# A change to a kernel

A Trainium2 kernel in raw Bass for eight cores. Each change is traced through the code before it is run; then its result is given, and at the end why.

## The inputs

From the reference program:

~~~python
kernel_name = 'mk_seq_preln_d1_jaxref_2048_b43df5'
~~~

The reference program's inputs, by name, type and shape, before any split over the cores:

~~~text
L0_attn_x: float32 [4, 4096, 2048]
L0_attn_Wq: float32 [2048, 2048]
L0_attn_bq: float32 [2048]
L0_attn_Wk: float32 [2048, 2048]
L0_attn_bk: float32 [2048]
L0_attn_Wv: float32 [2048, 2048]
L0_attn_bv: float32 [2048]
L0_attn_Wo: float32 [2048, 2048]
L0_attn_bo: float32 [2048]
L0_ffn_w_gate: float32 [8192, 2048]
L0_ffn_w_up: float32 [8192, 2048]
L0_ffn_w_down: float32 [2048, 8192]
~~~

## The kernel

This version passes the check below. Parts that the changes do not touch are left out, as marked.

~~~python
import numpy as np
from contextlib import ExitStack
import concourse.bass as bass
import concourse.mybir as mybir
from concourse.bass_utils import run_bass_kernel_spmd
F32 = mybir.dt.float32
BF16 = mybir.dt.bfloat16
FP8 = mybir.dt.float8e4
I32 = mybir.dt.int32
AF = mybir.ActivationFunctionType
ALU = mybir.AluOpType
AX = mybir.AxisListType
D = 2048
S = 4096
NH = 16
DH = 128
DF = 8192
OWN = 2048
NIC = D // 128
NW_OWN = OWN // 512
NW_KV = S // 512
NKB = S // 128
TWO_PI = 2.0 * np.pi
CH = float(np.round(TWO_PI * 2 ** 11) * 2.0 ** -11)
CM = float(np.round((TWO_PI - CH) * 2 ** 25) * 2.0 ** -25)
CL = float(np.round((TWO_PI - CH - CM) * 2 ** 39) * 2.0 ** -39)
CR = float(np.float32(TWO_PI - CH - CM - CL))
IH = float(np.float32(1.0 / TWO_PI))
IL = float(np.float32(1.0 / TWO_PI - IH))
PH = float(np.float32(np.pi / 2))
PM2 = float(np.float32(np.pi / 2 - PH))
PL2 = float(np.float32(np.pi / 2 - PH - PM2))
PIM = float(np.nextafter(np.float32(np.pi), np.float32(0.0)))
MAGIC = float(3 * 2 ** 51)
RND = float(3 * 2 ** 22)
SCALE = float(np.float32(1.0 / np.sqrt(128.0)))
class _RInst:
    __slots__ = ("incs",)
    def __init__(self):
        self.incs = []
    def then_inc(self, sem, val=1):
        self.incs.append((sem, val))
        return self
class Rec:
    FUSE = ("tensor_tensor", "tensor_scalar", "scalar_tensor_tensor", "tensor_copy",
            "tensor_reduce", "reciprocal", "memset", "activation")
    def __init__(self, name):
        self.name = name
        self.ops = []
        self.seen = {}
    def _op(self, meth, *a, **k):
        inst = _RInst()
        self.ops.append((meth, a, k, inst))
        return inst
    def __getattr__(self, meth):
        if meth.startswith("_") or meth in ("name", "ops", "seen", "replay"):
            raise AttributeError(meth)
        return lambda *a, **k: self._op(meth, *a, **k)
# ... lines 59 to 78 left out
    def __init__(self, h, name):
        self.h = h
        self.name = name
        self.v = 0
    def inc(self, inst, n=1):
        inst.then_inc(self.h, n)
        self.v += n
        return self.v
def build_program(upto=99):
    nc = bass.Bass("TRN2", target_bir_lowering=False)
    d_xkv = nc.dram_tensor("xkv", [S, D], F32, kind="ExternalInput")
    d_WqT = nc.dram_tensor("WqT", [D, D], F32, kind="ExternalInput")
    d_WkT = nc.dram_tensor("WkT", [D, D], F32, kind="ExternalInput")
    d_WvT = nc.dram_tensor("WvT", [D, D], F32, kind="ExternalInput")
    d_WoT = nc.dram_tensor("WoT", [D, D], F32, kind="ExternalInput")
    d_bqT = nc.dram_tensor("bqT", [128, NH], F32, kind="ExternalInput")
    d_bkT = nc.dram_tensor("bkT", [128, NH], F32, kind="ExternalInput")
    d_bqS = nc.dram_tensor("bqS", [128, NH], F32, kind="ExternalInput")
    d_bkS = nc.dram_tensor("bkS", [128, NH], F32, kind="ExternalInput")
    d_bvb = nc.dram_tensor("bvb", [128, D], F32, kind="ExternalInput")
    d_bob = nc.dram_tensor("bob", [128, D], F32, kind="ExternalInput")
    d_wgT = nc.dram_tensor("wgT", [D, DF], F32, kind="ExternalInput")
    d_wuT = nc.dram_tensor("wuT", [D, DF], F32, kind="ExternalInput")
    d_wdT = nc.dram_tensor("wdT", [DF, D], F32, kind="ExternalInput")
    d_qpos = nc.dram_tensor("qpos", [1, OWN], F32, kind="ExternalInput")
    d_pos = nc.dram_tensor("pos", [1, NKB + 128], F32, kind="ExternalInput")
    d_kpos = nc.dram_tensor("kpos", [128, NKB], F32, kind="ExternalInput")
    d_jcol = nc.dram_tensor("jcol", [128, 1], F32, kind="ExternalInput")
    d_sgn = nc.dram_tensor("sgn", [128, 1], F32, kind="ExternalInput")
    d_ident = nc.dram_tensor("ident", [128, 128], F32, kind="ExternalInput")
    d_out = nc.dram_tensor("out", [OWN, D], F32, kind="ExternalOutput")
    d_xlnkv = nc.dram_tensor("xlnkv", [S, D], BF16)
    d_qT = nc.dram_tensor("qTd", [D, OWN], BF16)
    d_kT = nc.dram_tensor("kTd", [D, S], BF16)
    d_v = nc.dram_tensor("vd", [NH, 128, NKB, 128], BF16)
    d_x1 = nc.dram_tensor("x1d", [OWN, D], F32)
    d_xint = nc.dram_tensor("xintd", [OWN, D], BF16)
    d_h = nc.dram_tensor("hd", [NW_OWN, DF // 512, 128, 2048], F32)
    d_wdt = nc.dram_tensor("wdtd", [4, 8, 128, 4096], FP8)
    Y = Rec("sync")
    T = Rec("tensor")
    V = Rec("vector")
    Sc = Rec("scalar")
    G = Rec("gpsimd")
    RECS = [Y, T, V, Sc, G]
    st = ExitStack()
    sems = []
    def mksem(name):
        s = Sem(st.enter_context(nc.semaphore(name)), name)
        sems.append(s)
        return s
    sT = mksem("sT")
    sV = mksem("sV")
    sS = mksem("sS")
    sG = mksem("sG")
    dm = {n: mksem("d_" + n) for n in
          ["misc", "x0", "x1", "xt0", "xt1", "w0", "st0", "st1", "q0", "q1",
           "kv0", "kv1", "c0", "c1", "h0", "h1", "o0", "o1", "p0", "p1",
           "g0", "g1", "u0", "u1", "dd0", "dd1", "wr0", "wr1", "wr2", "tn0",
           "tn1", "wa0", "wa1", "wb0", "wb1", "gx0", "gx1", "gs0", "gs1", "gi",
           "W0", "W1", "W2", "xl0", "xl1", "xl2", "ls0", "ls1", "bv", "bv1", "vs0", "vs1",
           "r0", "r1", "r2"] + [f"t{w}" for w in range(8)]}
    def wait(rec, *toks):
        for sem, val in toks:
            if val > rec.seen.get(sem.name, 0):
                rec.seen[sem.name] = val
                rec.wait_ge(sem.h, val)
    def barrier_all():
        for r in RECS:
            wait(r, *[(s, s.v) for s in sems])
    sb = lambda name, shape, dt: st.enter_context(nc.sbuf_tensor(name, shape, dt))
    g_ones_row = sb("g_ones_row", [1, 128], F32)
    g_ones_col = sb("g_ones_col", [128, 1], F32)
    g_ident = sb("g_ident", [128, 128], BF16)
    g_sxinv = sb("g_sxinv", [128, NW_OWN * 4], F32)
    g_rec127 = sb("g_rec127", [128, 1], F32)
    g_hamax = sb("g_hamax", [128, NW_OWN * 4], F32)
    wstats = {}
    for mi in range(3):
        wstats[mi] = (sb(f"p4a_swn{mi}", [128, 1], F32),
                      sb(f"p4a_tau{mi}", [128, 1], F32),
                      sb(f"p4a_ntau{mi}", [128, 1], F32))
    pA = st.enter_context(ExitStack())
    sbA = lambda name, shape, dt: pA.enter_context(nc.sbuf_tensor(name, shape, dt))
# ... lines 163 to 166 left out
    sb01 = lambda name, shape, dt: p01.enter_context(nc.sbuf_tensor(name, shape, dt))
# ... lines 168 to 179 left out
    big = [st.enter_context(nc.psum_tensor(f"big{i}", [128, 1024], F32)) for i in range(2)]
    pb = [big[i // 2][:, (i % 2) * 512:(i % 2 + 1) * 512] for i in range(4)]
    pb += [st.enter_context(nc.psum_tensor(f"pb{i}", [128, 512], F32))[:] for i in (4, 5)]
    prel = [(sT, 0)] * 8
    def vop(meth, *a, **k):
        wait(V, (sV, sV.v))
        return sV.inc(getattr(V, meth)(*a, **k))
    def sop(meth, *a, **k):
        wait(Sc, (sS, sS.v))
        return sS.inc(getattr(Sc, meth)(*a, **k))
    def gop(meth, *a, **k):
        wait(G, (sG, sG.v))
        return sG.inc(getattr(G, meth)(*a, **k))
    def top(meth, *a, **k):
        return sT.inc(getattr(T, meth)(*a, **k))
    gop("memset", g_ones_row[:], 1.0)
    gop("memset", g_ones_col[:], 1.0)
    gop("memset", g_onesb[:], 1.0)
    gop("memset", g_sel[:], 0.0)
    gop("memset", g_sel[:, 15:16], 1.0)
    gop("memset", g_Bd[:], 0.0)
    gop("memset", g_c10k[:], 10000.0)
    gop("memset", g_c127[:], 127.0)
    gop("memset", g_sxinv[:], 0.0)
    memtok = (sG, sG.v)
    with ExitStack() as p1:
        sb1 = lambda name, shape, dt: p1.enter_context(nc.sbuf_tensor(name, shape, dt))
        banks = pb + [p1.enter_context(nc.psum_tensor(f"p1b{i}", [128, 512], F32))[:]
                      for i in (6, 7)]
        xT = [sb1(f"p1_xT{w}", [128, NIC * 512], BF16) for w in range(NW_KV)]
        W0f, W1f, W2f = [sb1(f"p1_W{i}", [128, 4096], F32) for i in range(3)]
        R1 = sb1("p1_R1", [128, 6144], F32)
        bvt = sb1("p1_bv", [128, 512], F32)
        vo = [sb1(f"p1_vo{i}", [128, 512], BF16) for i in range(2)]
        lnS = sb1("p1_lnS", [128, 3 * 32], F32)
        wcol = sb1("p1_wcol", [128, 64], F32)
        wtot = sb1("p1_wtot", [128, 6], F32)
        wa_tot = sb1("p1_watot", [1, 1], F32)
        wat = [R1[:, 4096 + i * 1024:5120 + i * 1024] for i in range(2)]
        posr = W0f[0:1, 1792:1952]
        qposr = vo[0][0:1, 0:256].bitcast(F32)
        xsem = [dm["xl0"], dm["xl1"], dm["xl2"]]
        x7 = xT[7][:].bitcast(F32)
        xb = [R1[:, 0:2048], R1[:, 2048:4096], x7[:, 0:2048]]
        lnb = [R1[:, 4096:5120].bitcast(BF16), x7[:, 2048:3072].bitcast(BF16)]
        NEARLY = 24
        xslot = [b % 3 if b < NEARLY else b % 2 for b in range(NKB)]
        lslot = [b % 2 if b < NEARLY else 0 for b in range(NKB)]
        def x_load(b):
            xsem[xslot[b]].inc(Sc.dma_start(xb[xslot[b]], d_xkv.ap()[b * 128:(b + 1) * 128, :]),
                               16)
        def x_load_after(b):
            later = [c for c in range(b + 1, NKB) if xslot[c] == xslot[b]]
            if later:
                x_load(later[0])
        for b in range(3):
            x_load(b)
        for ap_d, t_s in [(d_jcol, g_jcol), (d_sgn, g_sgn), (d_bqT, g_bqT), (d_bkT, g_bkT),
                          (d_bqS, g_bqS), (d_bkS, g_bkS), (d_kpos, g_kpos)]:
            dm["misc"].inc(Y.dma_start(t_s[:], ap_d.ap()), 16)
        dm["misc"].inc(Y.dma_start(qposr, d_qpos.ap()[0:1, 0:128]), 16)
        bvsem = {0: dm["bv"], 1: dm["bv1"]}
        bvbuf = {0: R1[:, 5120:5632], 1: R1[:, 5632:6144], 2: bvt[:], 3: bvt[:]}
        def bv_load(g, *frees):
            wait(Y, *frees)
            bvsem[g % 2].inc(Y.dma_start(bvbuf[g], d_bvb.ap()[:, g * 512:(g + 1) * 512]), 16)
            return (bvsem[g % 2], bvsem[g % 2].v)
        bvtok = {g: bv_load(g) for g in range(2)}
        bvtok[2] = bv_load(2)
        misctok = (dm["misc"], dm["misc"].v)
        wld = [dm["W0"], dm["W1"], dm["W2"]]
        wtok = {}
        KQ = [(k, g) for k in ("k", "q") for g in range(8)]
        WV = [W0f, W1f, W2f, W1f]
        WSRC = {"v": d_WvT, "k": d_WkT, "q": d_WqT}
        wbuf = {("v", g): WV[g][:].bitcast(BF16) for g in range(4)}
        wsm = {("v", g): wld[(0, 1, 2, 1)[g]] for g in range(4)}
        for j, u in enumerate(KQ):
            o = ((j + 1) % 2) * 2048
            wbuf[u] = W0f[:, o:o + 2048].bitcast(BF16)
            wsm[u] = (wld[0], wld[2])[j % 2]
        def W_load(u, *frees):
            wait(G, *frees)
            cw = 512 if u[0] == "v" else 256
            for part in range(4):
                src = WSRC[u[0]].ap()[part * 512:(part + 1) * 512,
                                      u[1] * cw:(u[1] + 1) * cw].rearrange(
                    "(c p) o -> p c o", p=128)
                dst = wbuf[u][:, part * 4 * cw:(part + 1) * 4 * cw].rearrange(
                    "p (c o) -> p c o", c=4)
                wsm[u].inc(G.dma_start(dst, src), 16)
            wtok[u] = (wsm[u], wsm[u].v)
        W_load(("v", 0))
        W_load(("v", 1))
        dm["w0"].inc(G.dma_start(g_ident[:], d_ident.ap()), 16)
        identtok = (dm["w0"], dm["w0"].v)
        W_load(("v", 2))
        wait(V, memtok)
        vop("reciprocal", g_c127[:], g_c127[:])
        wait(T, (sV, sV.v), memtok)
        top("matmul", banks[7][:, 0:1], g_ones_row[:], g_c127[:], start=True, stop=True)
        wait(T, misctok)
        top("matmul", banks[6][:, 0:128], g_ones_row[:], qposr, start=True, stop=True)
        wait(V, (sT, sT.v), misctok)
        vop("tensor_copy", g_rec127[:], banks[7][:, 0:1])
        vop("tensor_scalar", g_mask2[:, 0:128], banks[6][:, 0:128], g_kpos[:, 0:1], None,
            ALU.is_ge)
        vop("tensor_scalar", g_mask2[:, 128:256], banks[6][:, 0:128], g_kpos[:, 4:5], None,
            ALU.is_ge)
        bankfree = {i: (sV, sV.v) for i in range(8)}
        lsem = [dm["ls0"], dm["ls1"]]
        lfree = [None, None]
        lntok = {}
        def ln_stats(b):
            sl = xslot[b]
            st3 = lnS[:, (b % 3) * 32:(b % 3 + 1) * 32]
            wait(V, (xsem[sl], xsem[sl].v))
            for i in range(4):
                sV.inc(V.bn_stats(st3[:, i * 6:(i + 1) * 6], xb[sl][:, i * 512:(i + 1) * 512]))
            vop("bn_aggr", st3[:, 24:26], st3[:, 0:24])
            vop("tensor_scalar", st3[:, 26:27], st3[:, 25:26], 1e-5, None, ALU.add)
            wait(Sc, (sV, sV.v))
            sop("activation", st3[:, 27:28], st3[:, 26:27], AF.Ln)
            sop("activation", st3[:, 28:29], st3[:, 27:28], AF.Exp, bias=0.0, scale=-0.5)
            return (sS, sS.v)
        def ln_norm(b, rtok):
            sl = xslot[b]
            so = lslot[b]
            st3 = lnS[:, (b % 3) * 32:(b % 3 + 1) * 32]
            wait(V, rtok)
            vop("scalar_tensor_tensor", st3[:, 29:30], st3[:, 24:25], -1.0, st3[:, 28:29],
                ALU.mult, ALU.mult)
            wait(Sc, (sV, sV.v))
            if lfree[so]:
                wait(Sc, lfree[so])
            sop("activation", lnb[so], xb[sl], AF.Identity, bias=st3[:, 29:30],
                scale=st3[:, 28:29])
            wait(Sc, (sS, sS.v))
            lsem[so].inc(Sc.dma_start(d_xlnkv.ap()[b * 128:(b + 1) * 128, :], lnb[so]), 16)
            lfree[so] = lntok[b] = (lsem[so], lsem[so].v)
            x_load_after(b)
        xttok = {}
        def xT_load(w):
            wait(Y, *[lntok[b] for b in range(4 * w, 4 * w + 4)])
            for ic in range(NIC):
                dm[f"t{w}"].inc(Y.dma_start(
                    xT[w][:, ic * 512:(ic + 1) * 512],
                    d_xlnkv.ap()[w * 512:(w + 1) * 512, ic * 128:(ic + 1) * 128],
                    transpose=True), 16)
            xttok[w] = (dm[f"t{w}"], dm[f"t{w}"].v)
        vsem = [dm["vs0"], dm["vs1"]]
        vfree = [None, None]
        nbank = [0]
        nvo = [0]
        vlast = {}
        def v_unit(b, g):
            w = b // 4
            bk = nbank[0] % 7
            nbank[0] += 1
            wb = wbuf[("v", g)]
            wait(T, wtok[("v", g)], xttok[w], bankfree[bk])
            for ic in range(NIC):
                m = T.matmul(banks[bk], xT[w][:, ic * 512 + (b % 4) * 128:
                                              ic * 512 + (b % 4 + 1) * 128],
                             wb[:, ic * 512:(ic + 1) * 512],
                             start=(ic == 0), stop=(ic == NIC - 1))
            sT.inc(m)
            vlast[g] = (sT, sT.v)
            e = nvo[0] % 2
            nvo[0] += 1
            wait(V, (sT, sT.v), bvtok[g])
            if vfree[e]:
                wait(V, vfree[e])
            sV.inc(V.tensor_tensor(vo[e][:], banks[bk], bvbuf[g], ALU.add))
            bankfree[bk] = (sV, sV.v)
            wait(Y, (sV, sV.v))
            vsem[e].inc(Y.dma_start(
                d_v.ap()[g * 4:(g + 1) * 4, :, b, :].rearrange("h p d -> p h d"),
                vo[e][:].rearrange("p (h d) -> p h d", h=4)), 16)
            vfree[e] = (vsem[e], vsem[e].v)
        VLAG = 8
        for b in range(NKB + VLAG):
            if b < NKB:
                rt = ln_stats(b)
            if b >= VLAG:
                for g in range(2):
                    v_unit(b - VLAG, g)
            if b < NKB:
                ln_norm(b, rt)
                if b % 4 == 3:
                    xT_load(b // 4)
        lnend = (sS, sS.v)
        W_load(("v", 3), vlast[1])
        W_load(("k", 0), vlast[0])
        items = []
        for mi, (wd, Rr, Cc) in enumerate([(d_wgT, D, DF), (d_wuT, D, DF), (d_wdT, DF, D)]):
            for ti in range(Rr // 128):
                for c in range(Cc // 1024):
                    items.append((mi, wd.ap()[ti * 128:(ti + 1) * 128, c * 1024:(c + 1) * 1024]))
        wsem = [dm["wb0"], dm["wb1"]]
        wfree = [(sV, sV.v)] * 2
        wi = [0]
        wpend = []
        def wa_load():
            k = wi[0]
            if k >= len(items):
                return
            wi[0] += 1
            sl = k % 2
            wait(Y, wfree[sl])
            wsem[sl].inc(Y.dma_start(wat[sl], items[k][1]), 16)
            wpend.append((k, (wsem[sl], wsem[sl].v)))
        def wa_reduce():
            if not wpend:
                return
            k, tok = wpend.pop(0)
            sl = k % 2
            j = k % 64
            if sl == 0:
                wait(V, tok, *([wcoltok[0]] if j == 0 and k else []))
                sV.inc(V.tensor_reduce(wcol[:, j // 2:j // 2 + 1], wat[sl], AX.X, ALU.add,
                                       apply_absolute_value=True))
                wfree[sl] = (sV, sV.v)
            else:
                wait(Sc, tok, *([wcoltok[0]] if j == 1 and k > 1 else []))
                sS.inc(Sc.activation(wat[sl], wat[sl], AF.Abs,
                                     accum_out=wcol[:, 32 + j // 2:33 + j // 2]))
                wfree[sl] = (sS, sS.v)
            if j == 63:
                wait(V, (sS, sS.v), (sV, sV.v))
                vop("tensor_reduce", wtot[:, k // 64:k // 64 + 1], wcol[:], AX.X, ALU.add)
                wcoltok[0] = (sV, sV.v)
            wa_load()
        wcoltok = [None]
        wa_n = [0]
        def wa_step():
            n = (wa_n[0] + 1) * 3 // 2 - wa_n[0] * 3 // 2
            wa_n[0] += 1
            for _ in range(n):
                wa_reduce()
        wa_load()
        wa_load()
        tt = [W0f[:, i * 320:(i + 1) * 320] for i in range(4)]
        tsm = W0f[:, 1280:1344]
        ttab = W0f[:, 1344:1664]
        tbase = W0f[:, 1664:1792]
        wait(Y, vlast[0])
        dm["misc"].inc(Y.dma_start(posr, d_pos.ap()), 16)
        postok = (dm["misc"], dm["misc"].v)
        hi, lo, w1, w2 = tt
        NT = NKB + 128
        def tables():
# ... lines 432 to 435 left out
            vop("tensor_scalar", tsm[0:1, 1:2], tsm[0:1, 0:1], -1.0 / 64.0, None, ALU.mult)
            bk = nbank[0] % 7
            nbank[0] += 1
            wait(T, (sV, sV.v), bankfree[bk], postok)
            top("matmul", banks[bk][:, 0:1], g_ones_row[:], tsm[0:1, 1:2], start=True, stop=True)
            top("matmul", banks[bk][:, 128:128 + NT], g_ones_row[:], posr, start=True,
# ... lines 442 to 484 left out
        def table_block(b, which):
            sinP, cosP = ttab[:, NKB:NT], ttab[:, NT + NKB:2 * NT]
            tab, c0 = (Ctab, 0) if which == 0 else (Stab, 64)
            out = tab[:, b * 128:(b + 1) * 128]
            vop("tensor_scalar", out, cosP, tbase[:, c0 + b:c0 + b + 1], None, ALU.mult)
            vop("scalar_tensor_tensor", out, sinP, tbase[:, c0 + 32 + b:c0 + 33 + b], out,
                ALU.mult, ALU.add)
# ... lines 492 to 544 left out
        def square():
            i, kind, h, w, nw, rtok, dtok = sqq.pop(0)
            e3 = i % 3
            wait(Sc, rtok, sqfree[e3])
            sS.inc(Sc.activation(sq[e3], ro[e3], AF.Square))
            rofree[e3] = [dtok, (sS, sS.v)]
            normq.append((i, kind, h, w, nw, (sS, sS.v)))
        def norm():
            i, kind, h, w, nw, stok = normq.pop(0)
            e3 = i % 3
            wait(T, stok)
            if w == 0:
                wait(T, pNfree[0])
            top("matmul", pN[0:16, :], g_sel[:, 15 - w:31 - w], sq[e3],
                start=(w == 0), stop=(w == nw - 1))
            sqfree[e3] = (sT, sT.v)
            if w == nw - 1:
                wait(V, (sT, sT.v))
                nm = nmk if kind == "k" else nmq
                vop("tensor_reduce", nm[0:16, h:h + 1], pN[0:16, :], AX.X, ALU.max)
                pNfree[0] = (sV, sV.v)
# ... lines 566 to 569 left out
        for gi, u in enumerate(KQ):
# ... lines 571 to 575 left out
            for hh in range(2):
                h = g * 2 + hh
                for w in range(nw):
                    xw = w if kind == "k" else 2 * w
                    bk = nbank[0] % 7
                    nbank[0] += 1
                    wait(T, wtok[u], bankfree[bk])
                    for ic in range(NIC):
                        m = T.matmul(banks[bk], wb[:, ic * 256 + hh * 128:
# ... lines 585 to 603 left out
            wlast[gi] = (sT, sT.v)
        while ropeq:
            rope_tail()
        while sqq:
            square()
        while normq:
            norm()
        while wpend:
            wa_reduce()
        for mi, (Rr, Cc) in enumerate([(D, DF), (D, DF), (DF, D)]):
            b_swn, b_tau, b_ntau = wstats[mi]
            wait(V, (sS, sS.v))
            vop("tensor_tensor", wtot[:, 2 * mi:2 * mi + 1], wtot[:, 2 * mi:2 * mi + 1],
                wtot[:, 2 * mi + 1:2 * mi + 2], ALU.add)
            wait(T, (sV, sV.v), bankfree[mi])
            top("matmul", banks[mi][0:1, 0:1], wtot[:, 2 * mi:2 * mi + 1], g_ones_col[:],
                start=True, stop=True)
            wait(V, (sT, sT.v))
            vop("tensor_scalar", wa_tot[:], banks[mi][0:1, 0:1], 1.0 / (Rr * Cc), 1e-5,
                ALU.mult, ALU.max)
            wait(T, (sV, sV.v))
            top("matmul", banks[mi][:, 0:1], g_ones_row[:], wa_tot[:], start=True, stop=True)
            wait(V, (sT, sT.v))
            vop("tensor_scalar", b_swn[:], banks[mi][:, 0:1], -1.0, None, ALU.mult)
            vop("tensor_scalar", b_tau[:], banks[mi][:, 0:1], 0.5, None, ALU.mult)
            vop("tensor_scalar", b_ntau[:], banks[mi][:, 0:1], -0.5, None, ALU.mult)
        identf = R1[:, 4096:4224]
        wait(V, identtok, *wfree)
        vop("tensor_copy", identf, g_ident[:])
        wait(T, (sV, sV.v), *[bankfree[b] for b in (3, 4)])
        for j, nm in enumerate((nmk, nmq)):
            sT.inc(T.transpose(banks[3 + j][:, 0:128], nm, identf))
            wait(V, (sT, sT.v))
            vop("tensor_reduce", g_nB[0:16, j:j + 1], banks[3 + j][0:16, 0:16], AX.X, ALU.max)
        wait(Sc, (sV, sV.v))
        sop("activation", g_nB[0:16, 0:2], g_nB[0:16, 0:2], AF.Ln)
        wait(V, (sS, sS.v))
        vop("tensor_tensor", g_nB[0:16, 2:3], g_nB[0:16, 0:1], g_nB[0:16, 1:2], ALU.add)
        wait(Sc, (sV, sV.v))
        sop("activation", g_nB[0:16, 3:4], g_nB[0:16, 2:3], AF.Exp, bias=0.0, scale=0.5)
        wait(V, (sS, sS.v))
        vop("tensor_scalar", g_Bd[0:16, :], g_ident[0:16, 0:16], g_nB[0:16, 3:4], -SCALE,
            ALU.mult, ALU.mult)
        wait(T, (sV, sV.v), bankfree[5])
        top("matmul", banks[5][:, 0:NH], ones128, g_Bd[:], start=True, stop=True)
        wait(V, (sT, sT.v))
# ... lines 650 to 654 left out
    NTB = OWN // 128
    with ExitStack() as p2:
        sb2 = lambda name, shape, dt: p2.enter_context(nc.sbuf_tensor(name, shape, dt))
        pb67 = [p2.enter_context(nc.psum_tensor(f"p2b{i}", [128, 512], F32)) for i in (6, 7)]
        psum_s, psum_o = pb67
        ctxp = [pb[4], pb[5]]
        Wosb = sb2("p2_Wo", [128, NIC * D], BF16)
        NKV = 3
        qTb = [sb2(f"p2_qT{i}", [128, 512], BF16) for i in range(NKV)]
        kTb = [sb2(f"p2_kT{i}", [128, S], BF16) for i in range(NKV)]
        vb = [sb2(f"p2_v{i}", [128, S], BF16) for i in range(NKV)]
        NEB = 4
        LAG = 3
        Eb = [sb2(f"p2_E{i}", [128, 1024], BF16) for i in range(NEB)]
        rinv = [sb2(f"p2_rinv{i}", [128, 512], F32) for i in range(2)]
        ctxT = [sb2(f"p2_ctxT{i}", [128, NH * 512], BF16) for i in range(2)]
        xres = [sb2(f"p2_xr{i}", [128, D], F32) for i in range(2)]
        x1b = [sb2(f"p2_x1{i}", [128, D], F32) for i in range(2)]
        xib = sb2("p2_xi", [128, D], BF16)
        bst = sb2("p2_bst", [128, 24], F32)
        bag = [sb2(f"p2_bag{i}", [128, 2], F32) for i in range(2)]
        rs = [sb2(f"p2_rs{i}", [128, 1], F32) for i in range(2)]
        cw = [sb2(f"p2_cw{i}", [128, 1], F32) for i in range(6)]
        g_bob = sb2("p2_bob", [128, D], F32)
        dm["misc"].inc(Y.dma_start(g_bob[:], d_bob.ap()), 16)
        bobtok = (dm["misc"], dm["misc"].v)
        wsem = dm["w0"]
        for part in range(4):
            rows = d_WoT.ap()[part * 512:(part + 1) * 512, :].rearrange(
                "(c p) o -> p c o", p=128)
            dst3 = Wosb[:, part * 4 * D:(part + 1) * 4 * D].rearrange(
                "p (c o) -> p c o", c=4)
            wsem.inc(G.dma_start(dst3, rows), 16)
# ... lines 688 to 691 left out
        def load_head(n):
            if n >= len(heads):
                return
            t, h = heads[n]
            sl = n % NKV
            if hfree[sl]:
                wait(Y, hfree[sl])
            W = 1024 * (t + 1)
            hsem[sl].inc(Y.dma_start(qTb[sl][:], d_qT.ap()[h * 128:(h + 1) * 128,
                                                           t * 512:(t + 1) * 512]), 16)
            hsem[sl].inc(Y.dma_start(kTb[sl][:, :W], d_kT.ap()[h * 128:(h + 1) * 128, :W]), 16)
            hsem[sl].inc(Y.dma_start(
                vb[sl][:, :W], d_v.ap()[h].rearrange("p k d -> p (k d)")[:, :W]), 16)
            htok.append((hsem[sl], hsem[sl].v))
        load_head(0)
        load_head(1)
        load_head(2)
        def pairs_of(t):
            diag = [(8 * t + j, 8 * t + 4 + j, j * 128) for j in range(4)]
            return diag + [(2 * i, 2 * i + 1, None) for i in range(4 * t)]
        scfree = [(sS, 0), (sS, 0)]
        Efree = [None] * NEB
        sumfree = [(sS, 0)]
        ctxfree = [(sV, 0), (sV, 0)]
        ctxTfree = [None, None]
        ctxdone = {}
# ... lines 718 to 726 left out
        def xr_load(tb):
# ... lines 728 to 734 left out
            def add_bo():
                wait(V, tok, bobtok)
                xrtok[tb] = (sV, vop("tensor_tensor", xres[sl][:], xres[sl][:], g_bob[:],
                                     ALU.add))
            return add_bo
        def ln2(tb):
# ... lines 741 to 745 left out
            def store_x1():
                wait(G, (sV, sV.v))
                x1sem[sl].inc(G.dma_start(d_x1.ap()[tb * 128:(tb + 1) * 128, :], x1[:]), 16)
            def stats(i):
                def f():
                    if i == 0:
                        store_x1()
                    vop("bn_stats", bst[:, i * 6:(i + 1) * 6], x1[:, i * 512:(i + 1) * 512])
                return f
            def aggr():
                vop("bn_aggr", bag[sl][:], bst[:])
                vop("tensor_scalar", rs[sl][:], var, 1e-5, None, ALU.add)
                wait(Sc, (sV, sV.v))
                sop("activation", rs[sl][:], rs[sl][:], AF.Ln)
                sop("activation", rs[sl][:], rs[sl][:], AF.Exp, bias=0.0, scale=-0.5)
            def fmax():
                vop("tensor_reduce", mx, x1[:], AX.X, ALU.max)
            def fmin():
                vop("tensor_reduce", mn, x1[:], AX.X, ALU.min)
            def cols():
                vop("tensor_tensor", a, mx, mean, ALU.subtract)
                vop("tensor_tensor", b, mean, mn, ALU.subtract)
                vop("tensor_tensor", a, a, b, ALU.max)
                wait(V, (sS, sS.v))
                vop("tensor_tensor", a, a, rs[sl][:], ALU.mult)
                vop("tensor_scalar", a, a, 1e-5, None, ALU.max)
                vop("tensor_scalar", g_sxinv[:, tb:tb + 1], a, g_rec127[:], None, ALU.mult)
                vop("reciprocal", b, g_sxinv[:, tb:tb + 1])
                vop("tensor_tensor", s6, rs[sl][:], b, ALU.mult)
                vop("tensor_tensor", s7, mean, s6, ALU.mult)
                vop("tensor_scalar", s7, s7, -1.0, None, ALU.mult)
            def scale():
                wait(V, (x1sem[sl], x1sem[sl].v))
                vop("tensor_scalar", x1[:], x1[:], s6, s7, ALU.mult, ALU.add)
            def rnd():
                wait(V, *xifree)
                vop("tensor_scalar", xib[:], x1[:], RND, -RND, ALU.add, ALU.add)
                x1free[sl] = [(sV, sV.v)]
                wait(G, (sV, sV.v))
                xisem.inc(G.dma_start(d_xint.ap()[tb * 128:(tb + 1) * 128, :], xib[:]), 16)
                xifree[:] = [(xisem, xisem.v)]
            return [stats(0), stats(1), stats(2), stats(3), aggr, fmax, fmin, cols, scale, rnd]
        def wo_group(w, g, bank):
            tbl, dmc = g // 4, g % 4
            tb = w * 4 + tbl
            def mm(c):
                def f():
                    if c == 0:
                        wait(T, (wsem, wsem.v), ctxdone[(w, NH - 1)])
                        if bank in wofree:
                            wait(T, wofree[bank])
                    m = T.matmul(WOB[bank],
                                 ctxT[w % 2][:, c * 512 + tbl * 128:c * 512 + (tbl + 1) * 128],
# ... lines 799 to 806 left out
            def evac():
                if tb not in xrtok:
                    pend.pop(tb)()
                wait(V, (sT, sT.v), xrtok[tb], *(x1free[tb % 2] if dmc == 0 else []))
                vop("tensor_tensor", x1b[tb % 2][:, dmc * 512:(dmc + 1) * 512], WOB[bank],
                    xres[tb % 2][:, dmc * 512:(dmc + 1) * 512], ALU.add)
# ... lines 813 to 820 left out
        WOB = {0: psum_o[:], 1: pb[0], 2: pb[1], 3: pb[2], 4: pb[3]}
# ... lines 822 to 830 left out
        def consume(g):
            n, t, h, i, np_, (ka, kb, c0) = steps[g]
            sl = n % NKV
            e = g % NEB
            cx = ctxp[n % 2]
            wait(T, done[g])
            if i == 0:
                wait(T, ctxfree[n % 2])
            for half, kk in enumerate((ka, kb)):
                lo = c0 or 0
                T.matmul(cx[:, lo:512], vb[sl][:, kk * 128:(kk + 1) * 128],
                         Eb[e][:, half * 512 + lo:(half + 1) * 512],
                         start=(i == 0 and half == 0), stop=(i == np_ - 1 and half == 1))
            if i == 0:
                wait(T, sumfree[0])
            for half in range(2):
                lo = c0 or 0
                m = T.matmul(psum_s[:, lo:512], g_onesb[:],
                             Eb[e][:, half * 512 + lo:(half + 1) * 512],
                             start=(i == 0 and half == 0), stop=(i == np_ - 1 and half == 1))
            sT.inc(m)
            Efree[e] = (sT, sT.v)
            if i == np_ - 1:
                hfree[sl] = (sT, sT.v)
                epi.append((n, t, h, (sT, sT.v)))
        def epilogue():
            n, t, h, tok = epi.pop(0)
            r = rinv[n % 2]
            wait(Sc, tok)
            wait(Sc, ctxfree[n % 2])
            sop("activation", r[:], psum_s[:], AF.Identity)
            sumfree[0] = (sS, sS.v)
            wait(V, (sS, sS.v))
            vop("reciprocal", r[:], r[:])
            if h == 0 and ctxTfree[t % 2]:
                wait(V, ctxTfree[t % 2])
            vop("tensor_tensor", ctxT[t % 2][:, h * 512:(h + 1) * 512], ctxp[n % 2], r[:],
                ALU.mult)
            ctxfree[n % 2] = ctxdone[(t, h)] = (sV, sV.v)
            load_head(n + NKV)
        for g in range(len(steps) + LAG):
            if g < len(steps):
# ... lines 873 to 895 left out
                dst = Eb[e][:].rearrange("p (b q) -> p b q", b=2)[:, :, lo:512]
                sop("activation", dst, src, AF.Exp, bias=g_negB[:, h:h + 1], scale=SCALE)
                scfree[g % 2] = (sS, sS.v)
                etok = (sS, sS.v)
                if c0 is not None:
# ... lines 901 to 904 left out
                    etok = (sV, sV.v)
                done.append(etok)
                for _ in range(fillrate):
                    if fillq:
                        fillq.pop(0)()
            if g >= LAG:
                consume(g - LAG)
            if epi:
                epilogue()
            if vq and (g >= len(steps) or steps[g][5][2] is None):
                vq.pop(0)()
        while vq:
            vq.pop(0)()
        wofree.update({b: scfree[0] for b in (1, 2)})
        wofree.update({b: scfree[1] for b in (3, 4)})
        for g in range(16):
            for f in wo_group(3, g, g % 5):
                f()
            if g % 4 == 3:
                while vq:
                    vq.pop(0)()
        barrier_all()
    pA.close()
    if upto == 4:
        return nc, st, RECS
    swn_g, tau_g, ntau_g = wstats[0]
    swn_u, tau_u, ntau_u = wstats[1]
    swn_d, tau_d, ntau_d = wstats[2]
    NFW = DF // 512
    NTOK = OWN // 128
    with ExitStack() as p4:
        sb4 = lambda name, shape, dt: p4.enter_context(nc.sbuf_tensor(name, shape, dt))
        pbx = pb + [p4.enter_context(nc.psum_tensor(f"p4b{i}", [128, 512], F32))
# ... lines 938 to 948 left out
        vop("tensor_scalar", colu[:], g_sxinv[:, :NTOK], swn_u[:], None, ALU.mult)
        def row_of(col, bank, frees):
            for b in range(4):
                d = diag[b % 2]
                vop("tensor_scalar", d[:], identf[:], col[:, b:b + 1], None, ALU.mult)
                wait(T, (sV, sV.v), (sG, sG.v), *(frees if b == 0 else []))
                top("matmul", pbx[bank][:, b * 128:(b + 1) * 128], ones128[:], d[:],
                    start=True, stop=True)
                wait(V, (sT, sT.v))
            return (sT, sT.v)
        with ExitStack() as p4f:
            sbf = lambda name, shape, dt: p4f.enter_context(nc.sbuf_tensor(name, shape, dt))
# ... lines 961 to 983 left out
            job = [0]
            def w_load(src, k):
                sl = k % 3
                if wlfree[sl]:
                    wait(Y, wlfree[sl])
                wlsem[sl].inc(Y.dma_start(wfb[sl][:].rearrange("p (c o) -> p c o", c=src.shape[1])
                                          if len(src.shape) == 3 else wfb[sl][:], src), 16)
                return (wlsem[sl], wlsem[sl].v)
            def tern_a(k, ltok, tau):
                wait(V, ltok, (sV, sV.v))
                vop("tensor_scalar", wpb[:], wfb[k % 3][:], tau[:], None, ALU.is_gt)
            def tern_b(k, out, ntau, free):
                if free:
                    wait(V, free)
                vop("scalar_tensor_tensor", out, wfb[k % 3][:], ntau[:], wpb[:],
                    ALU.is_lt, ALU.subtract, saturate=False)
                wlfree[k % 3] = (sV, sV.v)
# ... lines 1001 to 1017 left out
            def feed_load():
                if queue:
                    k = job[0]
                    job[0] += 1
                    j = queue.pop(0)
                    loaded.append((k, j, w_load(j[0], k)))
            stripefree = [None, None]
            def tern_first():
                k, (src, out, tau, ntau, ti), ltok = loaded[0]
                tern_a(k, ltok, tau)
# ... lines 1028 to 1060 left out
            def row_max():
                e, w, tok = late.pop(0)
                ha = hacc[:, w * 512:(w + 1) * 512]
                wait(V, tok, accfree[w])
                sV.inc(V.tensor_tensor(ha, ha, abb[e][:], ALU.max))
                abfree[e] = accfree[w] = (sV, sV.v)
            for fw in range(NFW):
# ... lines 1068 to 1072 left out
                for fs in range(4):
                    for w in range(NW_OWN):
                        i = n[0]
                        n[0] += 1
                        bg, bu = i % 4, 4 + i % 4
                        wait(T, xtok[w], sttok[fw], bankfree[bg])
                        for ic in range(NIC):
                            mm = T.matmul(pbx[bg][:],
# ... lines 1081 to 1084 left out
                        gtok = (sT, sT.inc(mm))
                        wait(T, bankfree[bu])
                        for ic in range(NIC):
                            mm = T.matmul(pbx[bu][:],
# ... lines 1089 to 1114 left out
                        hs.inc(Y.dma_start(d_h.ap()[w, fw, :, fs * 512:(fs + 1) * 512],
                                           h[:]), 16)
                        wait(Sc, htok, *(abfree[e:e + 1] if i > 1 else []))
                        sS.inc(Sc.activation(abb[e][:], h[:], AF.Abs))
                        hfree[i % 3] = [(hs, hs.v), (sS, sS.v)]
# ... lines 1120 to 1126 left out
        sbd = lambda name, shape, dt: p4.enter_context(nc.sbuf_tensor(name, shape, dt))
# ... lines 1128 to 1157 left out
        lsem = [dm["h0"], dm["h1"], dm["dd0"]]
        lfree = [None] * 3
        qtok = {}
        downdone = {}
        QG = [(w, g) for w in range(NW_OWN) for g in range(16)]
        ql = []
        def q_load(k):
            if k >= len(QG):
                return
            w, g = QG[k]
            sl = k % 3
            if lfree[sl]:
                wait(Y, lfree[sl])
            lsem[sl].inc(Y.dma_start(hst[sl][:], d_h.ap()[w, g]), 16)
            ql.append((lsem[sl], lsem[sl].v))
# ... lines 1173 to 1189 left out
        def wd_load(k):
            if k >= len(wq):
                return
            w, dmc, c = wq[k]
            sl = k % 3
            if wdfree2[sl]:
                wait(Y, wdfree2[sl])
            wdsem[sl].inc(Y.dma_start(wds[sl][:], d_wdt.ap()[dmc, c]), 16)
            wl.append((wdsem[sl], wdsem[sl].v))
# ... lines 1199 to 1264 left out
def _finalize(nc, st, RECS):
    with nc.Block() as block:
        block.sync(lambda e: RECS[0].replay(e))
        block.tensor(lambda e: RECS[1].replay(e))
        block.vector(lambda e: RECS[2].replay(e))
        block.scalar(lambda e: RECS[3].replay(e))
        block.gpsimd(lambda e: RECS[4].replay(e))
    st.close()
    return nc
def build(upto=99):
    nc, st, RECS = build_program(upto)
    return _finalize(nc, st, RECS)
def own_index(par):
    return np.concatenate([np.arange(128 * g, 128 * (g + 1)) for g in range(par, NKB, 2)])
def kv_index(par):
    blocks = []
    for t in range(NW_OWN):
        for q in (par, 1 - par):
            blocks += [8 * t + 2 * j + q for j in range(4)]
    return np.concatenate([np.arange(128 * g, 128 * (g + 1)) for g in blocks])
def host_inputs(inputs):
# ... lines 1286 to 1291 left out
    bk = np.asarray(inputs["L0_attn_bk"], np.float32)
    bv = np.asarray(inputs["L0_attn_bv"], np.float32)
# ... lines 1294 to 1297 left out
    half = np.concatenate([np.arange(0, 128, 2), np.arange(1, 128, 2)])
# ... lines 1299 to 1313 left out
    jcol = np.tile(np.arange(64, dtype=np.float32), 2).reshape(128, 1)
# ... lines 1315 to 1331 left out
def kernel(**inputs):
    in_maps = host_inputs(inputs)
    nc = build()
    res = run_bass_kernel_spmd(nc, in_maps, core_ids=list(range(8)))
    out = np.empty((4, S, D), np.float32)
    for c in range(8):
        b, par = c // 2, c % 2
        out[b, own_index(par)] = np.asarray(res.results[c]["out"])
    return out
~~~

## The check

Each version is built for the chip and then run in the instruction-level simulator with its race detector on. The run must end, and the outputs must be finite and agree with the reference within bounds. A version can fail by a data race, a semaphore race, a deadlock, NaN or inf, wrong values, a read of memory that it has not written, or a refusal by the build. The simulator fills memory that was never written with NaN and refuses most reads of bytes that still belong to an earlier tile. The race detector takes semaphore waits and drains, with what follows from them, as order. Queue order serves between TensorE's matmuls and transposes, except in the row-tile case below; on another engine it does not order a compute instruction's write after an earlier compute instruction's read, whatever the distance. It also counts as data races, when nothing orders them, two engines on one PSUM bank and 32-partition quadrant, reads included; two matmuls from different row tiles of one tiling mode into one bank and quadrant; and two Pool instructions in which different Q7 cores both read or both write the same 16 partitions, the cores being counted from each operand's start partition. A wait on an engine's compute instruction covers its earlier compute instructions. Most reads of SBUF or PSUM bytes last written under another tensor's name are refused, padding included.

## Change 1, to the kernel above

~~~diff
--- before.py
+++ after.py
@@ -136,7 +136,7 @@
            "kv0", "kv1", "c0", "c1", "h0", "h1", "o0", "o1", "p0", "p1",
            "g0", "g1", "u0", "u1", "dd0", "dd1", "wr0", "wr1", "wr2", "tn0",
            "tn1", "wa0", "wa1", "wb0", "wb1", "gx0", "gx1", "gs0", "gs1", "gi",
-           "W0", "W1", "W2", "xl0", "xl1", "xl2", "ls0", "ls1", "bv", "bv1", "vs0", "vs1",
+           "W0", "W1", "W2", "xl0", "xl1", "xl2", "ls0", "ls1", "bv", "bv1", "bv2", "vs0", "vs1",
            "r0", "r1", "r2"] + [f"t{w}" for w in range(8)]}
     def wait(rec, *toks):
         for sem, val in toks:
@@ -202,6 +202,18 @@
     gop("memset", g_c127[:], 127.0)
     gop("memset", g_sxinv[:], 0.0)
     memtok = (sG, sG.v)
+    def mean_of(mi, col, bank, free, tot):
+        b_swn, b_tau, b_ntau = wstats[mi]
+        wait(T, (sV, sV.v), free)
+        top("matmul", bank[0:1, 0:1], col, g_ones_col[:], start=True, stop=True)
+        wait(V, (sT, sT.v))
+        vop("tensor_scalar", tot[:], bank[0:1, 0:1], 1.0 / (D * DF), 1e-5, ALU.mult, ALU.max)
+        wait(T, (sV, sV.v))
+        top("matmul", bank[:, 0:1], g_ones_row[:], tot[:], start=True, stop=True)
+        wait(V, (sT, sT.v))
+        vop("tensor_scalar", b_swn[:], bank[:, 0:1], -1.0, None, ALU.mult)
+        vop("tensor_scalar", b_tau[:], bank[:, 0:1], 0.5, None, ALU.mult)
+        vop("tensor_scalar", b_ntau[:], bank[:, 0:1], -0.5, None, ALU.mult)
     with ExitStack() as p1:
         sb1 = lambda name, shape, dt: p1.enter_context(nc.sbuf_tensor(name, shape, dt))
         banks = pb + [p1.enter_context(nc.psum_tensor(f"p1b{i}", [128, 512], F32))[:]
@@ -238,12 +250,12 @@
                           (d_bqS, g_bqS), (d_bkS, g_bkS), (d_kpos, g_kpos)]:
             dm["misc"].inc(Y.dma_start(t_s[:], ap_d.ap()), 16)
         dm["misc"].inc(Y.dma_start(qposr, d_qpos.ap()[0:1, 0:128]), 16)
-        bvsem = {0: dm["bv"], 1: dm["bv1"]}
+        bvsem = [dm["bv"], dm["bv1"], dm["bv2"], dm["bv2"]]
         bvbuf = {0: R1[:, 5120:5632], 1: R1[:, 5632:6144], 2: bvt[:], 3: bvt[:]}
         def bv_load(g, *frees):
             wait(Y, *frees)
-            bvsem[g % 2].inc(Y.dma_start(bvbuf[g], d_bvb.ap()[:, g * 512:(g + 1) * 512]), 16)
-            return (bvsem[g % 2], bvsem[g % 2].v)
+            bvsem[g].inc(Y.dma_start(bvbuf[g], d_bvb.ap()[:, g * 512:(g + 1) * 512]), 16)
+            return (bvsem[g], bvsem[g].v)
         bvtok = {g: bv_load(g) for g in range(2)}
         bvtok[2] = bv_load(2)
         misctok = (dm["misc"], dm["misc"].v)
@@ -269,11 +281,10 @@
                     "p (c o) -> p c o", c=4)
                 wsm[u].inc(G.dma_start(dst, src), 16)
             wtok[u] = (wsm[u], wsm[u].v)
+        dm["w0"].inc(G.dma_start(g_ident[:], d_ident.ap()), 16)
+        identtok = (dm["w0"], dm["w0"].v)
         W_load(("v", 0))
         W_load(("v", 1))
-        dm["w0"].inc(G.dma_start(g_ident[:], d_ident.ap()), 16)
-        identtok = (dm["w0"], dm["w0"].v)
-        W_load(("v", 2))
         wait(V, memtok)
         vop("reciprocal", g_c127[:], g_c127[:])
         wait(T, (sV, sV.v), memtok)
@@ -287,9 +298,10 @@
         vop("tensor_scalar", g_mask2[:, 128:256], banks[6][:, 0:128], g_kpos[:, 4:5], None,
             ALU.is_ge)
         bankfree = {i: (sV, sV.v) for i in range(8)}
-        lsem = [dm["ls0"], dm["ls1"]]
         lfree = [None, None]
         lntok = {}
+        tbank = [banks[6].bitcast(BF16), banks[7].bitcast(BF16)]
+        tfree = [bankfree[6], bankfree[7]]
         def ln_stats(b):
             sl = xslot[b]
             st3 = lnS[:, (b % 3) * 32:(b % 3 + 1) * 32]
@@ -314,19 +326,36 @@
                 wait(Sc, lfree[so])
             sop("activation", lnb[so], xb[sl], AF.Identity, bias=st3[:, 29:30],
                 scale=st3[:, 28:29])
-            wait(Sc, (sS, sS.v))
-            lsem[so].inc(Sc.dma_start(d_xlnkv.ap()[b * 128:(b + 1) * 128, :], lnb[so]), 16)
-            lfree[so] = lntok[b] = (lsem[so], lsem[so].v)
+            lntok[b] = (sS, sS.v)
+            wait(Sc, lntok[b])
             x_load_after(b)
         xttok = {}
-        def xT_load(w):
-            wait(Y, *[lntok[b] for b in range(4 * w, 4 * w + 4)])
-            for ic in range(NIC):
-                dm[f"t{w}"].inc(Y.dma_start(
-                    xT[w][:, ic * 512:(ic + 1) * 512],
-                    d_xlnkv.ap()[w * 512:(w + 1) * 512, ic * 128:(ic + 1) * 128],
-                    transpose=True), 16)
-            xttok[w] = (dm[f"t{w}"], dm[f"t{w}"].v)
+        def turn(b):
+            so = lslot[b]
+            x3 = xT[b // 4][:].rearrange("p (c t) -> p c t", c=NIC)
+            toks = []
+            wait(T, lntok[b], identtok)
+            for half in range(2):
+                wait(T, tfree[half])
+                for j in range(8):
+                    m = T.transpose(tbank[half][:, j * 128:(j + 1) * 128],
+                                    lnb[so][:, (half * 8 + j) * 128:(half * 8 + j + 1) * 128],
+                                    g_ident[:])
+                sT.inc(m)
+                dst = x3[:, half * 8:half * 8 + 8, (b % 4) * 128:(b % 4 + 1) * 128]
+                src = tbank[half].rearrange("p (c t) -> p c t", c=8)
+                if half == 0:
+                    wait(Sc, (sT, sT.v), *x7free[b // 4])
+                    sS.inc(Sc.activation(dst, src, AF.Identity))
+                    toks.append((sS, sS.v))
+                else:
+                    wait(V, (sT, sT.v), *x7free[b // 4])
+                    sV.inc(V.tensor_copy(dst, src))
+                    toks.append((sV, sV.v))
+                tfree[half] = toks[-1]
+            lfree[so] = (sT, sT.v)
+            xttok[b] = toks
+        x7free = {w: [] for w in range(NW_KV)}
         vsem = [dm["vs0"], dm["vs1"]]
         vfree = [None, None]
         nbank = [0]
@@ -334,10 +363,10 @@
         vlast = {}
         def v_unit(b, g):
             w = b // 4
-            bk = nbank[0] % 7
+            bk = nbank[0] % (6 if g < 2 else 7)
             nbank[0] += 1
             wb = wbuf[("v", g)]
-            wait(T, wtok[("v", g)], xttok[w], bankfree[bk])
+            wait(T, wtok[("v", g)], *xttok[b], bankfree[bk])
             for ic in range(NIC):
                 m = T.matmul(banks[bk], xT[w][:, ic * 512 + (b % 4) * 128:
                                               ic * 512 + (b % 4 + 1) * 128],
@@ -357,22 +386,25 @@
                 d_v.ap()[g * 4:(g + 1) * 4, :, b, :].rearrange("h p d -> p h d"),
                 vo[e][:].rearrange("p (h d) -> p h d", h=4)), 16)
             vfree[e] = (vsem[e], vsem[e].v)
-        VLAG = 8
-        for b in range(NKB + VLAG):
+        for b in range(NKB + 2):
             if b < NKB:
                 rt = ln_stats(b)
-            if b >= VLAG:
+                ln_norm(b, rt)
+                if b == NKB - 5:
+                    x7free[7] = [(sS, sS.v), (sV, sV.v)]
+            if 1 <= b <= NKB:
+                turn(b - 1)
+            if b >= 2:
                 for g in range(2):
-                    v_unit(b - VLAG, g)
-            if b < NKB:
-                ln_norm(b, rt)
-                if b % 4 == 3:
-                    xT_load(b // 4)
+                    v_unit(b - 2, g)
+            if b == 10:
+                W_load(("v", 2), (sT, sT.v))
+        bankfree[6], bankfree[7] = tfree
         lnend = (sS, sS.v)
         W_load(("v", 3), vlast[1])
         W_load(("k", 0), vlast[0])
         items = []
-        for mi, (wd, Rr, Cc) in enumerate([(d_wgT, D, DF), (d_wuT, D, DF), (d_wdT, DF, D)]):
+        for mi, (wd, Rr, Cc) in enumerate([(d_wgT, D, DF), (d_wuT, D, DF)]):
             for ti in range(Rr // 128):
                 for c in range(Cc // 1024):
                     items.append((mi, wd.ap()[ti * 128:(ti + 1) * 128, c * 1024:(c + 1) * 1024]))
@@ -411,12 +443,8 @@
                 wcoltok[0] = (sV, sV.v)
             wa_load()
         wcoltok = [None]
-        wa_n = [0]
         def wa_step():
-            n = (wa_n[0] + 1) * 3 // 2 - wa_n[0] * 3 // 2
-            wa_n[0] += 1
-            for _ in range(n):
-                wa_reduce()
+            wa_reduce()
         wa_load()
         wa_load()
         tt = [W0f[:, i * 320:(i + 1) * 320] for i in range(4)]
@@ -610,23 +638,11 @@
             norm()
         while wpend:
             wa_reduce()
-        for mi, (Rr, Cc) in enumerate([(D, DF), (D, DF), (DF, D)]):
-            b_swn, b_tau, b_ntau = wstats[mi]
-            wait(V, (sS, sS.v))
+        wait(V, (sS, sS.v))
+        for mi in range(2):
             vop("tensor_tensor", wtot[:, 2 * mi:2 * mi + 1], wtot[:, 2 * mi:2 * mi + 1],
                 wtot[:, 2 * mi + 1:2 * mi + 2], ALU.add)
-            wait(T, (sV, sV.v), bankfree[mi])
-            top("matmul", banks[mi][0:1, 0:1], wtot[:, 2 * mi:2 * mi + 1], g_ones_col[:],
-                start=True, stop=True)
-            wait(V, (sT, sT.v))
-            vop("tensor_scalar", wa_tot[:], banks[mi][0:1, 0:1], 1.0 / (Rr * Cc), 1e-5,
-                ALU.mult, ALU.max)
-            wait(T, (sV, sV.v))
-            top("matmul", banks[mi][:, 0:1], g_ones_row[:], wa_tot[:], start=True, stop=True)
-            wait(V, (sT, sT.v))
-            vop("tensor_scalar", b_swn[:], banks[mi][:, 0:1], -1.0, None, ALU.mult)
-            vop("tensor_scalar", b_tau[:], banks[mi][:, 0:1], 0.5, None, ALU.mult)
-            vop("tensor_scalar", b_ntau[:], banks[mi][:, 0:1], -0.5, None, ALU.mult)
+            mean_of(mi, wtot[:, 2 * mi:2 * mi + 1], banks[mi], bankfree[mi], wa_tot)
         identf = R1[:, 4096:4224]
         wait(V, identtok, *wfree)
         vop("tensor_copy", identf, g_ident[:])
@@ -666,7 +682,7 @@
         NEB = 4
         LAG = 3
         Eb = [sb2(f"p2_E{i}", [128, 1024], BF16) for i in range(NEB)]
-        rinv = [sb2(f"p2_rinv{i}", [128, 512], F32) for i in range(2)]
+        rinv = sb2("p2_rinv", [128, 512], F32)
         ctxT = [sb2(f"p2_ctxT{i}", [128, NH * 512], BF16) for i in range(2)]
         xres = [sb2(f"p2_xr{i}", [128, D], F32) for i in range(2)]
         x1b = [sb2(f"p2_x1{i}", [128, D], F32) for i in range(2)]
@@ -678,6 +694,40 @@
         g_bob = sb2("p2_bob", [128, D], F32)
         dm["misc"].inc(Y.dma_start(g_bob[:], d_bob.ap()), 16)
         bobtok = (dm["misc"], dm["misc"].v)
+        WP = 512
+        wat = [sb2(f"p2_wa{i}", [128, WP], F32) for i in range(2)]
+        wcol = sb2("p2_wcol", [128, 32], F32)
+        wtot = sb2("p2_wtot", [128, DF * D // (128 * WP * 32)], F32)
+        wsum = sb2("p2_wsum", [128, 1], F32)
+        wone = sb2("p2_wone", [1, 1], F32)
+        wasem = [dm["wb0"], dm["wb1"]]
+        wafree = [None, None]
+        waq = [(ti, c) for ti in range(DF // 128) for c in range(D // WP)]
+        wapend = []
+        wan = [0]
+        def wa_load():
+            if waq:
+                ti, c = waq.pop(0)
+                sl = wan[0] % 2
+                if wafree[sl]:
+                    wait(Y, wafree[sl])
+                wasem[sl].inc(Y.dma_start(wat[sl][:], d_wdT.ap()[ti * 128:(ti + 1) * 128,
+                                                                 c * WP:(c + 1) * WP]), 16)
+                wapend.append((wan[0], (wasem[sl], wasem[sl].v)))
+                wan[0] += 1
+        def wa_reduce():
+            if wapend:
+                k, tok = wapend.pop(0)
+                wait(V, tok)
+                j = k % 32
+                if j == 0:
+                    wait(V, (sV, sV.v))
+                sV.inc(V.tensor_reduce(wcol[:, j:j + 1], wat[k % 2][:], AX.X, ALU.add,
+                                       apply_absolute_value=True))
+                wafree[k % 2] = (sV, sV.v)
+                if j == 31:
+                    vop("tensor_reduce", wtot[:, k // 32:k // 32 + 1], wcol[:], AX.X, ALU.add)
+                wa_load()
         wsem = dm["w0"]
         for part in range(4):
             rows = d_WoT.ap()[part * 512:(part + 1) * 512, :].rearrange(
@@ -706,6 +756,8 @@
         load_head(0)
         load_head(1)
         load_head(2)
+        wa_load()
+        wa_load()
         def pairs_of(t):
             diag = [(8 * t + j, 8 * t + 4 + j, j * 128) for j in range(4)]
             return diag + [(2 * i, 2 * i + 1, None) for i in range(4 * t)]
@@ -855,9 +907,9 @@
                 epi.append((n, t, h, (sT, sT.v)))
         def epilogue():
             n, t, h, tok = epi.pop(0)
-            r = rinv[n % 2]
+            r = rinv
             wait(Sc, tok)
-            wait(Sc, ctxfree[n % 2])
+            wait(Sc, ctxfree[(n + 1) % 2])
             sop("activation", r[:], psum_s[:], AF.Identity)
             sumfree[0] = (sS, sS.v)
             wait(V, (sS, sS.v))
@@ -911,10 +963,16 @@
                 consume(g - LAG)
             if epi:
                 epilogue()
+            if g * 2 // 5 != (g + 1) * 2 // 5:
+                wa_reduce()
             if vq and (g >= len(steps) or steps[g][5][2] is None):
                 vq.pop(0)()
         while vq:
             vq.pop(0)()
+        while wapend:
+            wa_reduce()
+        vop("tensor_reduce", wsum[:], wtot[:], AX.X, ALU.add)
+        mean_of(2, wsum[:], psum_s, sumfree[0], wone)
         wofree.update({b: scfree[0] for b in (1, 2)})
         wofree.update({b: scfree[1] for b in (3, 4)})
         for g in range(16):
~~~

### Trace

1. The hunks, in order.
 - Semaphore list: adds `bv2`.
 - `mean_of`: a helper for the two matmuls and three scalings behind `wstats`.
 - bv loads: `bvsem[g]` replaces `bvsem[g % 2]`.
 - The `g_ident` load moves ahead of the W loads, and `W_load(("v", 2))` leaves the prologue.
 - `lsem` goes; `tbank` (banks 6 and 7 as bf16) and `tfree` arrive.
 - `ln_norm`: the store to `d_xlnkv` goes, `lntok[b]` becomes an sS value, and `lfree` is no longer set there.
 - `xT_load` becomes `turn(b)`: 16 PE transposes, evacuated by ScalarE (half 0) and VectorE (half 1).
 - `v_unit`: six banks for g < 2, and waits on `xttok[b]`.
 - Main loop: order `ln_stats(b)`, `ln_norm(b)`, `turn(b-1)`, `v_unit(b-2)`; `x7free[7]` is set at b = 27.
 - `items` loses `d_wdT`; `wa_step` does one reduce; the final means use `mean_of`.
 - Phase 2: a single `rinv`, new `wat`, `wcol`, `wtot`, `wsum`, `wone`, and reductions of `d_wdT` on `wb0`/`wb1`.
 - Epilogue waits on `ctxfree[(n + 1) % 2]`; `mean_of(2, ...)` runs on `psum_s`.

2. bv semaphores. g = 2 now counts on `bv2` alone, so three loads in flight sit on three semaphores and each token means its own 16. The call for g = 3 is left out; it would take `bv2` to 32 on the same buffer `bvt`. Nothing adverse shows here.

3. Ident and W loads. `g_ident` is loaded on the Pool queue with a cast F32 to BF16, which the Trainium skill allows only from GpSimd. `turn` waits on `identtok` before the first transpose. `W_load(("v", 2))` at b = 10 writes `W2f`, and any use goes through `wtok`. Closed.

4. Legality of the transposes. Each writes 128 bf16 columns at `j * 128`; eight fill 1024 bf16, or 2048 bytes, one bank. Input, identity and output are bf16 and each run is even and aligned, so every pair lands at its own address. The first T writes wait on `tfree`, which starts as the mask reads of banks 6 and 7. `v_unit` with `% (6 if g < 2 else 7)` keeps banks 0 to 5 in this loop, and `bankfree[6], bankfree[7] = tfree` hands them back afterwards.

5. The `lnb` slots: does each `turn(b)` read a buffer before its next writer? The unchanged line is `lslot = [b % 2 if b < NEARLY else 0 for b in range(NKB)]`, with NEARLY = 24.
 - Loop 0: `ln_norm(0)` writes `lnb[0]`.
 - Loop 1: `ln_norm(1)` writes `lnb[1]`, then `turn(0)` reads `lnb[0]` and sets `lfree[0]`.
 - Loop 2: `ln_norm(2)` waits on `lfree[0]` from `turn(0)`, then writes `lnb[0]`; `turn(1)` reads `lnb[1]`.
 With alternating slots, one block of lag is covered.

6. The same at the change of slot rule.
 - Loop 23: `ln_norm(23)` writes `lnb[1]`; `turn(22)` reads `lnb[0]` and sets `lfree[0]`.
 - Loop 24: `ln_norm(24)` waits on that and writes `lnb[0]`; `turn(23)` reads `lnb[1]` and sets `lfree[1]`.
 - Loop 25: `lslot[25]` is 0. `ln_norm(25)` waits on `lfree[0]`, still the token of `turn(22)`, and its activation writes block 25 into `lnb[0]`. Only afterwards is `turn(24)` recorded, reading `lnb[0]` as block 24.
 So the writer's release token omits the reader of block 24.

7. Does some other chain order the activation of block 25 and the transposes of block 24? On T, `turn(24)` waits on `lntok[24]` (the sS value of activation 24), on `identtok`, and on `tfree` from `turn(23)`: the ScalarE evacuation recorded in loop 24, before activation 25, and the VectorE copy of loop 24. The T work before it is `v_unit(22)`, whose waits are V evacuations, `xttok[22]` and weights. None reaches activation 25.
 In the other direction, activation 25 waits on the sV value of the block 25 statistics. VectorE's earlier work includes the copy of `turn(23)` and the evacuations of `v_unit(22)`, all dependent on T work before `turn(24)`. The ScalarE evacuation of `turn(23)` is also earlier. No chain contains `turn(24)`. A TensorE read and a ScalarE write of all 4096 bytes per partition of `lnb[0]` are therefore unordered.

8. Does the old code's lag explain why the slot rule was safe before? There, `ln_norm` set `lfree[so]` itself, from the store to `d_xlnkv`, so block 25 waited for the store of block 24. That setter went with the store and its substitute sits in `turn`, one loop too late for a single slot. The pattern repeats for blocks 26 to 31: `ln_norm(b)` sees only `turn(b-2)`. If the write wins, the transposes of block b-1 read block b, so values would differ as well.

9. `x7free`: `xT[7]` overlays `xb[2]` and `lnb[1]`. Their last users are block 23: VectorE statistics, the ScalarE activation, and the transposes of `turn(23)`. `turn(28)` writes `xT[7]` after waiting on the sS and sV of loop 27 and on its own sT, which covers earlier TensorE work. Closed by `*x7free[b // 4]`.

10. R1 reuse. `wat[0]` in phase 1 covers `lnb[0]`; its load waits on `wfree`, the sV value after the last `v_unit(31)` evacuation, which follows `turn(31)` on T. Ordered.

11. Phase 2. `rinv` has one buffer; epilogue n waits on `ctxfree[(n + 1) % 2]`, the multiply of epilogue n-1, its last reader. `wat` loads wait on `wafree`, and each slot has its own semaphore. There are 64 × 4 = 256 pieces, and `wtot` has 8 columns of 32, all written before `wsum` reads them. `mean_of(2, ...)` writes `psum_s` after `sumfree[0]`.

12. Space in phase 2. The printed p2 tensors come to 210232 bytes per partition against about 212,800 usable, up from 208016 before. The printed globals add 940 bytes; pA's allocations are left out, so the total cannot be formed and no refusal follows.

13. Weighing. The unordered pair on `lnb[0]` from block 25 onward holds on every schedule, as no wait joins the two sides. Stale or swapped values would be a consequence of that same fault. The forecast is that the race detector reports `lnb[0]`, ScalarE write against TensorE read, at blocks 24 and 25, before any output is compared.

Verdict before the run: it fails with a data race (chance of passing: 3 in 100).

### Result

The version failed with a data race.

~~~text
RaceCondition: Single-core race (core 0)
WRITE(p1_R1) without proper synchronization with prior op READ(p1_R1) which is PE instruction #1123, but this WRITE is only synchronized with PE instructions through #1122.
Prior Instruction I-4829 :  PE Matmult out=[dt.bfloat16@p1b6_set:[[1024, 128], [1, 128]]] in=[dt.bfloat16@g_ident_set:[[128, 128], [1, 128]], dt.bfloat16@p1_R1_set+8192:[[12288, 128], [1, 128]]] start_tensor_calc=True stop_tensor_calc=True is_transpose=True tile_size=(128, 128) tile_position=(0, 0) 
Current Instruction I-34993 : ACT Activation wait:S[sS]>=101 out=[dt.bfloat16@p1_R1_set+8192:[[12288, 128], [1, 2048]]] in=[dt.float32@p1_R1_set+2048:[[6144, 128], [1, 2048]], dt.float32@p1_lnS_set+61:[[96, 128], [1, 1]], dt.float32@p1_lnS_set+60:[[96, 128], [1, 1]], 0] func=ActivationFunctionType.Identity  update:S[sS]++1
~~~

## Trying a fix

Step 6 found it. The write, into `p1_R1` from bf16 element 8192, waits for sS>=101: `ln_norm(25)`. PE #1122 ends `v_unit(22)`; #1123 opens `turn(24)`, recorded later. Single-slot blocks need `turn(b - 1)` before `ln_norm(b)`; a second slot would overlap `xT[7]`.

~~~diff
--- before.py
+++ after.py
@@ -390,8 +390,11 @@
             if b < NKB:
                 rt = ln_stats(b)
+            if NEARLY < b <= NKB:
+                turn(b - 1)
+            if b < NKB:
                 ln_norm(b, rt)
                 if b == NKB - 5:
                     x7free[7] = [(sS, sS.v), (sV, sV.v)]
-            if 1 <= b <= NKB:
+            if 1 <= b <= NEARLY:
                 turn(b - 1)
             if b >= 2:
~~~

From loop 25 on, `turn(b - 1)` sets `lfree[0]` before `ln_norm(b)` waits on it, so each transpose of `lnb[0]` precedes its next write. Every wait still names a count recorded earlier, so no cycle arises, and no buffer or semaphore is added. `x7free[7]` still covers block 23. The remaining risk is a second fault of the large change in phase 2 or in left-out lines, which the early stop would have hidden. Chance of passing: 86 in 100.

The patched version passed the check.

The run confirms that this race is gone and that the check meets no second fault; the patched version was not run on a chip. The patch cures the fault: from loop 25 on, `lfree[0]` names the transposes of block b - 1 before `ln_norm(b)` waits on it. Given up for blocks 25 to 31 is the overlap of `ln_norm(b)` with those transposes. The direct transposes and the order up to loop 24 stay.

## Why change 1 failed

A write that reuses a buffer has to be ordered after the buffer's last reader. At `ln_norm(25)` the token `lfree[0]` still named the transposes of block 22, and no other wait reached those of block 24. That is the order which the message finds missing.

In the kernel before the change, `ln_norm` itself set `lfree[so]` from the store of the block, so the token was there in time.

The hazard exists on a chip too: the Trainium skill's architecture page calls unsynced concurrent access to the same memory a real hazard between independent engines. Whether wrong values appear there depends on timing, and it was not run.

The trace in hindsight. The forecast was right. Steps 6 and 7 decided it, and both hold. Step 4 slips in one detail: the mask operations read only bank 6, and bank 7 is read by the earlier copy into `g_rec127`; the starting token of `tfree` covers both, so its conclusion stands. The 210232, 208016 and 940 bytes of step 12 recount correctly, as do the 256 pieces and 8 columns of step 11. The build produced a program, which settles step 12's open space total. In step 2 the call for g = 3 rested on left-out lines. Step 8's pattern for blocks 26 to 31 follows from the code, but the message names only the first pair. The patched version does not have that pattern.

To carry over. When a buffer's release token moves from the producer's function to a consumer recorded later in the loop, run the loop where the slot rule narrows to one buffer, and check that the token found by the next write, or another wait before it, covers the latest reader.
